# A change to a kernel

A Trainium2 kernel in raw Bass. Each change is traced through the code before it is run; then its result is given, and at the end why.

## The inputs

The reference program's inputs, by name, type and shape:

~~~text
x: float32 [2, 1024, 2048]
ctx_4096: float32 [2, 2048, 2048]
g_xattn: float32 [1]
g_ffn: float32 [1]
L0_xattn_x1_scale: float32 [1]
L0_xattn_x1_zp: float32 [1]
L0_xattn_x2_scale: float32 [1]
L0_xattn_x2_zp: float32 [1]
L0_ffn_U: float32 [2048, 512]
L0_ffn_S: float32 [512]
L0_ffn_V: float32 [2048, 512]
~~~

## The kernel

This version passes the check below.

~~~python
import concourse.bass as bass
from concourse import mybir
from contextlib import ExitStack
def gated_block_program(nc, x, ctx_in, g_xattn, g_ffn, s1, z1, s2, z2, U, S, V, out):
    f32, bf16, f16, i32 = mybir.dt.float32, mybir.dt.bfloat16, mybir.dt.float16, mybir.dt.int32
    ALU, ACT, AX = mybir.AluOpType, mybir.ActivationFunctionType, mybir.AxisListType
    P = 128
    NB, SEQ, D = x.shape
    RANK = V.shape[1]
    KT = D // P
    RT = RANK // P
    W = 512
    NQ = D // W
    TB = SEQ // P
    NT = NB * TB
    CK = 2
    CQ = KT // CK
    CB = NQ * CQ
    NST = 4
    EPS = 1e-5
    MAGIC = 1.5 * 2.0 ** 23
    XS = 2.0 ** 9
    WS = 2.0 ** 14
    HS = 2.0 ** -15
    x_rows = x.rearrange("b s d -> (b s) d")
    out_rows = out.rearrange("b s d -> (b s) d")
    ctx_k = ctx_in.rearrange("b (k p) n -> b p k n", p=P)
    V_k = V.rearrange("(k p) r -> p k r", p=P)
    U_o = U.rearrange("(o p) r -> p o r", p=P)
    es = ExitStack()
    with es:
        def sb(name, shape, dt):
            return es.enter_context(nc.sbuf_tensor(name, shape, dt))
        def sem(name):
            return es.enter_context(nc.semaphore(name))
        q2 = sb("q2", [P, NQ, KT, W], bf16)
        v_hl = sb("v_hl", [P, KT, 2, W], f16)
        u_hl = sb("u_hl", [P, NQ, RT, 2, W], f16)
        ring = sb("ring", [P, 3, D], f32)
        qT = sb("qT", [P, 2, KT, P], bf16)
        xT_hi = sb("xT_hi", [P, KT, P], f16)
        xT_lo = sb("xT_lo", [P, KT, P], f16)
        piece = sb("piece", [P, 3, W], f32)
        qn = sb("qn", [P, 2, W], bf16)
        stage = sb("stage", [P, NST, CK, W], f32)
        hT_hi = sb("hT_hi", [P, RT, P], f16)
        hT_lo = sb("hT_lo", [P, RT, P], f16)
        corr = sb("corr", [P, D], f32)
        ident_f = sb("ident_f", [P, P], f32)
        ident_b = sb("ident_b", [P, P], bf16)
        ones_f = sb("ones_f", [P, P], f32)
        ones_b = sb("ones_b", [P, P], bf16)
        par = sb("par", [P, 6], f32)
        s_col = sb("s_col", [P, RT], f32)
        const = sb("const", [P, 24], f32)
        st1 = sb("st1", [P, NQ, 6], f32)
        st2 = sb("st2", [P, 2, NQ, 6], f32)
        ln1 = sb("ln1", [P, 8], f32)
        ln2 = sb("ln2", [P, 2, 8], f32)
        r1p = sb("r1p", [P, 2, NQ], f32)
        bvec = sb("bvec", [P, 2, 2], f32)
        ssq = sb("ssq", [P, 8 + 2 * NQ], f32)
        wsc = sb("wsc", [P, 1 + NQ, 5], f32)
        us_scale = sb("us_scale", [P, NQ, RT], f32)
        cy = sb("cy", [P, NQ], f32)
        def bank(name):
            return es.enter_context(nc.psum_tensor(name, [P, W], f32))
        acc = [bank("acc0"), bank("acc1")]
        hP = bank("hP")
        yP = [bank("y0"), bank("y1")]
        T = [bank("t0"), bank("t1"), bank("t2")]
        v_raw = u_hl[:, :, :, :, :].rearrange("p n r a w -> p (n r) (a w)").bitcast(f32)
        s_all = xT_hi[:, 0:2 * RT, :].rearrange("p k w -> p (k w)").bitcast(f32)
        junk = qn[:, :, :].rearrange("p a w -> p (a w)")
        (C_R1, C_R2, C_C1, C_C2, C_MC1, C_MC2, C_F1, C_F2, C_A, C_AF1, C_AF2, C_AFF, C_TG1, C_TG2,
         C_T0, C_SMAX, C_SMIN, C_TV) = [const[:, i:i + 1] for i in range(18)]
        P_S1, P_Z1, P_S2, P_Z2, P_G1, P_G2 = [par[:, i:i + 1] for i in range(6)]
        par_in = sem("par_in")
        x_in = sem("x_in")
        stage_in = [sem(f"stage_in{i}") for i in range(NST)]
        v_in = sem("v_in")
        y_stored = sem("y_stored")
        setup_ready = sem("setup_ready")
        tanh_ready = sem("tanh_ready")
        const_step = sem("const_step")
        ctx_scaled = sem("ctx_scaled")
        ctx_round = sem("ctx_round")
        q2_ready = sem("q2_ready")
        colsum_done = sem("colsum_done")
        corr_ready = sem("corr_ready")
        ln1_step = sem("ln1_step")
        ln1_sqrt = sem("ln1_sqrt")
        ln1_agg = sem("ln1_agg")
        ln1_agg2 = sem("ln1_agg2")
        st2_ready = sem("st2_ready")
        ln2_step = sem("ln2_step")
        ln2_sqrt = sem("ln2_sqrt")
        q_relu = sem("q_relu")
        q_round = sem("q_round")
        q_ready = sem("q_ready")
        t_written = sem("t_written")
        t_read = sem("t_read")
        row_step = sem("row_step")
        xc_ready = sem("xc_ready")
        s1_done = sem("s1_done")
        x1_ready = sem("x1_ready")
        xs_ready = sem("xs_ready")
        t_hi = sem("t_hi")
        mm3_done = sem("mm3_done")
        h_evac = sem("h_evac")
        y_done = sem("y_done")
        y_ready = sem("y_ready")
        sq_done = sem("sq_done")
        norm_sum = sem("norm_sum")
        norm_step = sem("norm_step")
        norm_sqrt = sem("norm_sqrt")
        split_hi = sem("split_hi")
        split_lo = sem("split_lo")
        ut_done = sem("ut_done")
        def base(u):
            return 2 * NQ + (2 * NQ + 1) * u - (NQ if u == NT - 1 else 0)
        def x_piece(u, p):
            return base(u) + p
        def h_piece(u):
            return base(u) + NQ
        def q_piece(t, j):
            return NQ * t + j if t < 2 else base(t - 2) + NQ + 1 + j
        def s1_unit(t, n):
            b, m = t // TB, t % TB
            return NQ * TB * b + (2 * n + m if m < 2 else NQ * m + n)
        def stage_count(c):
            extra = (D // P // CK) // NST if c >= CB else 0
            return 16 * (c // NST + 1 + extra)
        NU = D // P // CK
        N_CONST = 19
        NORM_STEPS = 7
        def boundary_chunks(u):
            b, n = u // TB + 1, u % TB - (TB - 2)
            return list(range(CB * b + CQ * n, CB * b + CQ * (n + 1))) if b < NB and n >= 0 else []
        has_s1 = lambda u: u % TB not in (0, TB - 1)
        has_last = lambda u: u % TB != TB - 1
        def unit_bank(t, n):
            m = t % TB
            return (yP, acc)[n % 2][m] if m < 2 else acc[s1_unit(t, n) % 2]
        def colsum_bank(b, n):
            return acc[0] if b > 0 and n == 0 else hP
        xq = lambda t, n: ring[:, t % 3, n * W:(n + 1) * W]
        tiles_of = lambda b: (TB * b, TB * b + 1)
        block = es.enter_context(nc.Block())
        @block.gpsimd
        def _(pool):
            nc.gpsimd.memset(ident_f[:, :], 0.0)
            nc.gpsimd.memset(ident_b[:, :], 0.0)
            nc.gpsimd.memset(ones_f[:, :], 1.0)
            nc.gpsimd.memset(ones_b[:, :], 1.0).then_inc(setup_ready, 1)
            pool.wait_ge(setup_ready, 1)
            for m in (ident_f, ident_b):
                nc.gpsimd.affine_select(out=m[:, :], in_=m[:, :], compare_op=ALU.not_equal, fill=1.0,
                                        base=0, pattern=[[-1, P]], channel_multiplier=1)\
                    .then_inc(setup_ready, 1)
        @block.sync
        def _(sp):
            def load_x(t):
                if t >= 3:
                    sp.wait_ge(y_stored, 32 * (t - 2))
                if t >= 1:
                    sp.wait_ge(x_in, 16 * t)
                sp.dma_start(ring[:, t % 3, :], x_rows[t * P:(t + 1) * P, :]).then_inc(x_in, 16)
            def load_chunks(b, n, first=0, end=CQ):
                for i in range(first, end):
                    c = CB * b + CQ * n + i
                    if NST <= c < CB or c >= CB + NST:
                        sp.wait_ge(q2_ready, c - NST + 1)
                    elif c >= CB:
                        sp.wait_ge(ut_done, NQ * RT)
                    sp.dma_start(stage[:, c % NST, :, :],
                                 ctx_k[b, :, CK * i:CK * i + CK, n * W:(n + 1) * W])\
                        .then_inc(stage_in[c % NST], 16)
            load_x(0)
            for i, a in enumerate((s1, z1, s2, z2, g_xattn, g_ffn)):
                with nc.allow_non_contiguous_dma(reason="one scalar to all partitions"):
                    sp.dma_start(par[:, i:i + 1], a.rearrange("(o a) -> o a", o=1).to_broadcast([P, 1]))\
                        .then_inc(par_in, 16)
            with nc.allow_non_contiguous_dma(reason="512 scales"):
                sp.dma_start(s_col[:, :], S.rearrange("(r p) -> p r", p=P)).then_inc(par_in, 16)
            sp.dma_start(s_all, S.rearrange("(o a) -> o a", o=1).to_broadcast([P, RANK])).then_inc(par_in, 16)
            load_chunks(0, 0)
            load_x(1)
            load_chunks(0, 1)
            load_chunks(0, 2)
            for i in range(4):
                sp.dma_start(v_raw[:, 4 * i:4 * i + 4, :], V_k[:, 4 * i:4 * i + 4, :]).then_inc(v_in, 16)
            load_chunks(0, 3)
            load_x(2)
            for i in range(NU):
                if i < NST:
                    sp.wait_ge(q2_ready, CB - NST + i + 1)
                else:
                    sp.wait_ge(ut_done, RT * ((i - NST) // 2 + 1))
                sp.dma_start(stage[:, i % NST, :, :], U_o[:, CK * i:CK * i + CK, :])\
                    .then_inc(stage_in[i % NST], 16)
            for u in range(NT - 3):
                if u % TB == TB - 2:
                    load_chunks(u // TB + 1, 0)
                    load_chunks(u // TB + 1, 1, 0, NST)
                if u % TB == TB - 1:
                    load_chunks(u // TB + 1, 1, NST, CQ)
                    for n in range(2, NQ):
                        load_chunks(u // TB + 1, n)
                load_x(u + 3)
        @block.tensor
        def _(pe):
            def q_transpose(t, j):
                i = q_piece(t, j)
                pe.wait_ge(q_ready, NQ * t + j + 1)
                if i >= 3:
                    pe.wait_ge(t_read, i - 2)
                dst = T[i % 3][:, 0:W // 2].bitcast(bf16)
                for k in range(4):
                    mm = nc.tensor.transpose(dst[:, k * P:(k + 1) * P], qn[:, j % 2, k * P:(k + 1) * P], ident_b[:, :])
                mm.then_inc(t_written, 1)
            def f_transpose(i):
                pe.wait_ge(t_read, i - 2)
                for k in range(4):
                    mm = nc.tensor.transpose(T[i % 3][:, k * P:(k + 1) * P], piece[:, i % 3, k * P:(k + 1) * P],
                                             ident_f[:, :])
                mm.then_inc(t_written, 1)
            def x_transpose(u, p):
                pe.wait_ge(xs_ready, NQ * u + p + 1)
                f_transpose(x_piece(u, p))
            def colsum(b, n, k0=0, k1=KT):
                if k0 == 0 and b > 0 and n == 0:
                    pe.wait_ge(x1_ready, NQ * TB * b)
                if k0 == 0 and b > 0 and n == 1:
                    pe.wait_ge(h_evac, TB * b)
                if k0 == 0 and n > 0:
                    pe.wait_ge(corr_ready, NQ * b + n)
                for k in range(k0, k1):
                    if k % CK == 0:
                        pe.wait_ge(q2_ready, CB * b + CQ * n + k // CK + 1)
                    mm = nc.tensor.matmul(colsum_bank(b, n)[:, :], ones_b[:, :], q2[:, n, k, :],
                                          start=(k == 0), stop=(k == KT - 1))
                if k1 == KT:
                    mm.then_inc(colsum_done, 1)
            def s1_part(t, n, k0, k1):
                i, b, m = s1_unit(t, n), t // TB, t % TB
                if k0 == 0:
                    pe.wait_ge(t_read, q_piece(t, NQ - 1) + 1)
                    if m >= 2:
                        pe.wait_ge(x1_ready, i - 1)
                    elif n >= 2:
                        pe.wait_ge(x1_ready, s1_unit(t, n - 2) + 1)
                    elif b > 0 and n == 0:
                        pe.wait_ge(y_ready, NQ * TB * b)
                    elif b > 0:
                        pe.wait_ge(x1_ready, NQ * TB * b)
                        pe.wait_ge(corr_ready, NQ * b + 1)
                    if i == 8:
                        pe.wait_ge(split_lo, 2 * KT)
                for k in range(k0, k1):
                    mm = nc.tensor.matmul(unit_bank(t, n)[:, :], qT[:, t % 2, k, :], q2[:, n, k, :],
                                          start=(k == 0), stop=(k == KT - 1))
                if k1 == KT:
                    mm.then_inc(s1_done, 1)
            def mm3(u, k0=0, k1=KT):
                if k0 == 0:
                    pe.wait_ge(corr_ready, NQ * (u // TB + 1))
                    if u == 0:
                        pe.wait_ge(split_lo, KT)
                    else:
                        pe.wait_ge(h_evac, u)
                for k in range(k0, k1):
                    if k % 4 == 0:
                        pe.wait_ge(t_read, x_piece(u, k // 4) + 1)
                    nc.tensor.matmul(hP[:, :], xT_hi[:, k, :], v_hl[:, k, 0, :], start=(k == 0), stop=False)
                    nc.tensor.matmul(hP[:, :], xT_hi[:, k, :], v_hl[:, k, 1, :], start=False, stop=False)
                    mm = nc.tensor.matmul(hP[:, :], xT_lo[:, k, :], v_hl[:, k, 0, :], start=False, stop=(k == KT - 1))
                if k1 == KT:
                    mm.then_inc(mm3_done, 1)
            def mm4(u, n):
                i = NQ * u + n
                if n == 0:
                    pe.wait_ge(t_read, h_piece(u) + 1)
                if u % TB == 0 and n < 2:
                    pe.wait_ge(x1_ready, s1_unit(u + 1, 2) + 1)
                if u == 0:
                    pe.wait_ge(split_lo, KT + RT * NQ if n < 2 else KT + RT * (n + 1))
                if i >= 2:
                    pe.wait_ge(y_ready, i - 1)
                for r in range(RT):
                    nc.tensor.matmul(yP[i % 2][:, :], hT_hi[:, r, :], u_hl[:, n, r, 0, :], start=(r == 0), stop=False)
                    nc.tensor.matmul(yP[i % 2][:, :], hT_hi[:, r, :], u_hl[:, n, r, 1, :], start=False, stop=False)
                    mm = nc.tensor.matmul(yP[i % 2][:, :], hT_lo[:, r, :], u_hl[:, n, r, 0, :],
                                          start=False, stop=(r == RT - 1))
                mm.then_inc(y_done, 1)
            def pair(b):
                t0, t1 = tiles_of(b)
                if b == 0:
                    pe.wait_ge(setup_ready, 3)
                    for j in range(NQ):
                        q_transpose(t0, j)
                for n in range(NQ):
                    if b == 0 or n > 0:
                        colsum(b, n)
                    s1_part(t0, n, 0, KT)
                    if b == 0 and n == 0:
                        for j in range(NQ):
                            q_transpose(t1, j)
                    if n < NQ - 1:
                        s1_part(t1, n, 0, KT)
                    if b == 0 and n == 1:
                        pe.wait_ge(sq_done, 8)
                        nc.tensor.matmul(T[2][:, 0:8], ones_f[:, :], ssq[:, 0:8], start=True, stop=True)\
                            .then_inc(norm_sum, 1)
            def u_quarter(n):
                pe.wait_ge(sq_done, 8 + 2 * n + 2)
                if n == 0:
                    pe.wait_ge(x1_ready, s1_unit(0, NQ - 1) + 1)
                    pe.wait_ge(x1_ready, s1_unit(1, 2) + 1)
                else:
                    pe.wait_ge(norm_step, NORM_STEPS * n + 1)
                nc.tensor.matmul(acc[0][:, 0:2], ones_f[:, :], ssq[:, 8 + 2 * n:10 + 2 * n], start=True, stop=True)\
                    .then_inc(norm_sum, 1)
                for r in range(RT):
                    q = RT * n + r
                    if q >= 2:
                        pe.wait_ge(split_lo, KT + q - 1)
                    for k in range(4):
                        i = 2 * n + k // 2
                        mm = nc.tensor.transpose(yP[q % 2][:, k * P:(k + 1) * P],
                                                 stage[:, i % NST, k % 2, r * P:(r + 1) * P], ident_f[:, :])
                    mm.then_inc(ut_done, 1)
            def stage2_block(u):
                t = u + 1
                if has_s1(u):
                    for n in range(NQ - 1):
                        s1_part(t, n, 0, KT)
                        x_transpose(u, n)
                    x_transpose(u, NQ - 1)
                else:
                    if u == 0:
                        pe.wait_ge(norm_step, 1)
                    for p in range(NQ):
                        x_transpose(u, p)
                if u == 0:
                    for n in range(NQ):
                        u_quarter(n)
                        mm3(u, 4 * n, 4 * n + 4)
                else:
                    mm3(u)
                fill = None
                if has_last(u):
                    fill = lambda k0, k1: s1_part(t, NQ - 1, k0, k1)
                elif u + 1 < NT:
                    fill = lambda k0, k1: colsum(u // TB + 1, 0, k0, k1)
                if fill:
                    fill(0, KT // 2)
                pe.wait_ge(h_evac, u + 1)
                f_transpose(h_piece(u))
                if fill:
                    fill(KT // 2, KT)
                q = u + 2 < NT
                for n in range(NQ):
                    mm4(u, n)
                    if q and n < 2:
                        q_transpose(u + 2, n)
                    if q and n == 2:
                        q_transpose(u + 2, 2)
                        q_transpose(u + 2, 3)
            for b in range(NB):
                pair(b)
                for u in range(TB * b, TB * b + TB):
                    stage2_block(u)
        @block.scalar
        def _(act):
            def chunks(cs):
                for c in cs:
                    act.wait_ge(stage_in[c % NST], stage_count(c))
                    a = stage[:, c % NST, :, :]
                    nc.scalar.activation(a, a, ACT.Relu, bias=P_Z2, scale=C_R2).then_inc(ctx_scaled, 1)
            def sqrt1(t):
                act.wait_ge(ln1_step, 6 * t + 2)
                nc.scalar.activation(ln1[:, 3:4], ln1[:, 2:3], ACT.Sqrt).then_inc(ln1_sqrt, 1)
            def sqrt2(u):
                act.wait_ge(ln2_step, 6 * u + 2)
                nc.scalar.activation(ln2[:, u % 2, 3:4], ln2[:, u % 2, 2:3], ACT.Sqrt).then_inc(ln2_sqrt, 1)
            def relu(t, j):
                i = q_piece(t, j)
                act.wait_ge(ln1_step, 6 * t + 6)
                if i >= 3:
                    act.wait_ge(t_written, i - 2)
                nc.scalar.activation(piece[:, i % 3, :], xq(t, j), ACT.Relu, bias=ln1[:, 6:7], scale=ln1[:, 5:6])\
                    .then_inc(q_relu, 1)
            def centre(t, j):
                i = q_piece(t, j)
                act.wait_ge(q_round, NQ * t + j + 1)
                if NQ * t + j >= 2:
                    ip = q_piece(t, j - 2) if j >= 2 else q_piece(t - 1, j + 2)
                    act.wait_ge(t_written, ip + 1)
                if t >= 2:
                    act.wait_ge(row_step, 2 * (t - 1))
                nc.scalar.activation(qn[:, j % 2, :], piece[:, i % 3, :], ACT.Identity, bias=C_MC1,
                                     accum_out=r1p[:, t % 2, j:j + 1]).then_inc(q_ready, 1)
            def hi(i, dst):
                act.wait_ge(t_written, i + 1)
                nc.scalar.activation(dst, T[i % 3][:, :], ACT.Copy).then_inc(t_hi, 1)
            def h_out(u):
                i = h_piece(u)
                act.wait_ge(mm3_done, u + 1)
                act.wait_ge(t_written, i - 2)
                nc.scalar.activation(piece[:, i % 3, :], hP[:, :], ACT.Copy, scale=HS).then_inc(h_evac, 1)
            def square(i, src):
                if i:
                    act.wait_ge(sq_done, i)
                nc.scalar.activation(junk, src.rearrange("p k w -> p (k w)"), ACT.Square, accum_out=ssq[:, i:i + 1])\
                    .then_inc(sq_done, 1)
            def norm_root(w):
                act.wait_ge(norm_step, NORM_STEPS * w + 1)
                nc.scalar.activation(wsc[:, w, 1:2], wsc[:, w, 0:1], ACT.Sqrt).then_inc(norm_sqrt, 1)
            def v_norm():
                act.wait_ge(v_in, 64)
                for i in range(8):
                    square(i, v_raw[:, 2 * i:2 * i + 2, :])
                norm_root(0)
            def v_high(i):
                act.wait_ge(norm_step, NORM_STEPS)
                nc.scalar.activation(v_hl[:, i, 0, :], v_raw[:, i, :], ACT.Copy, scale=wsc[:, 0, 3:4])\
                    .then_inc(split_hi, 1)
            def u_quarter(n):
                for i in (2 * n, 2 * n + 1):
                    act.wait_ge(stage_in[i % NST], 16 * (CB // NST + i // NST + 1))
                    square(8 + i, stage[:, i % NST, :, :])
                norm_root(n + 1)
                act.wait_ge(norm_step, NORM_STEPS * (n + 2))
                for r in range(RT):
                    q = RT * n + r
                    act.wait_ge(split_lo, KT)
                    act.wait_ge(ut_done, q + 1)
                    nc.scalar.activation(u_hl[:, n, r, 0, :], yP[q % 2][:, :], ACT.Copy, scale=us_scale[:, n, r:r + 1])\
                        .then_inc(split_hi, 1)
            def pair(b):
                t0, t1 = tiles_of(b)
                if b == 0:
                    act.wait_ge(par_in, 16 * 8)
                    nc.scalar.activation(C_TG1, P_G1, ACT.Tanh).then_inc(tanh_ready, 1)
                    nc.scalar.activation(C_TG2, P_G2, ACT.Tanh).then_inc(tanh_ready, 1)
                    act.wait_ge(const_step, N_CONST)
                    quantise(t0)
                    chunks(range(0, CQ))
                    quantise(t1)
                    chunks(range(CQ, 3 * CQ))
                    v_norm()
                    for i in range(CQ):
                        chunks([3 * CQ + i])
                        v_high(i)
                    for i in range(CQ, KT):
                        v_high(i)
                else:
                    chunks(range(CB * b + 2 * CQ, CB * b + CB))
                sqrt2(t0)
            def quantise(t):
                sqrt1(t)
                for j in range(3):
                    relu(t, j)
                centre(t, 0)
                centre(t, 1)
                relu(t, 3)
                centre(t, 2)
                centre(t, 3)
            def stage2_block(u):
                q, t = u + 2 < NT, u + 2
                for p in range(NQ):
                    hi(x_piece(u, p), xT_hi[:, 4 * p:4 * p + 4, :].rearrange("p k w -> p (k w)"))
                if u == 0:
                    for n in range(NQ):
                        u_quarter(n)
                if q:
                    sqrt1(t)
                chunks(boundary_chunks(u)[:4])
                h_out(u)
                hi(h_piece(u), hT_hi[:, :, :].rearrange("p k w -> p (k w)"))
                if q:
                    for j in range(3):
                        relu(t, j)
                    centre(t, 0)
                    centre(t, 1)
                if has_last(u):
                    sqrt2(u + 1)
                if q:
                    relu(t, 3)
                    centre(t, 2)
                    centre(t, 3)
                chunks(boundary_chunks(u)[4:])
                for hf in range(2):
                    act.wait_ge(y_ready, NQ * u + 2 * hf + 2)
                    act.dma_start(out_rows[u * P:(u + 1) * P, hf * D // 2:(hf + 1) * D // 2],
                                  ring[:, u % 3, hf * D // 2:(hf + 1) * D // 2]).then_inc(y_stored, 16)
            for b in range(NB):
                pair(b)
                for u in range(TB * b, TB * b + TB):
                    stage2_block(u)
            act.wait_ge(y_stored, 32 * NT)
        const_steps = [0]
        @block.vector
        def _(dve):
            ts, stt, tt = nc.vector.tensor_scalar, nc.vector.scalar_tensor_tensor, nc.vector.tensor_tensor
            def step(ins):
                const_steps[0] += 1
                ins.then_inc(const_step, 1)
                dve.wait_ge(const_step, const_steps[0])
            def constants():
                dve.wait_ge(par_in, 16 * 8)
                for s, r in ((P_S1, C_R1), (P_S2, C_R2)):
                    step(nc.vector.reciprocal(r, s))
                for z, c, mc, f in ((P_Z1, C_C1, C_MC1, C_F1), (P_Z2, C_C2, C_MC2, C_F2)):
                    step(ts(C_T0, z, 0.0, 255.0, ALU.max, ALU.min))
                    step(ts(mc, C_T0, MAGIC, None, ALU.add))
                    step(ts(c, mc, MAGIC, None, ALU.subtract))
                    step(tt(f, z, c, ALU.subtract))
                    step(ts(mc, mc, -1.0, None, ALU.mult))
                dve.wait_ge(tanh_ready, 2)
                step(stt(C_A, C_TG1, P_S1, P_S2, ALU.mult, ALU.mult))
                step(stt(C_AF1, C_A, -1.0, C_F1, ALU.mult, ALU.mult))
                step(stt(C_AF2, C_A, -1.0, C_F2, ALU.mult, ALU.mult))
                step(stt(C_AFF, C_AF1, -float(D), C_F2, ALU.mult, ALU.mult))
                step(nc.vector.tensor_reduce(C_SMAX, s_all, AX.X, ALU.max))
                step(nc.vector.tensor_reduce(C_SMIN, s_all, AX.X, ALU.min))
                step(stt(C_SMAX, C_SMIN, -1.0, C_SMAX, ALU.mult, ALU.max))
            def stats1(t):
                s = 6 * t
                dve.wait_ge(x_in, 16 * (t + 1))
                if t >= 1:
                    dve.wait_ge(q_relu, NQ * t)
                for n in range(NQ):
                    ins = nc.vector.bn_stats(st1[:, n, :], xq(t, n))
                ins.then_inc(ln1_step, 1)
                dve.wait_ge(ln1_step, s + 1)
                nc.vector.bn_aggr(ln1[:, 0:2], st1[:, :, :]).then_inc(ln1_agg, 1)
                dve.wait_ge(ln1_agg, t + 1)
                ts(ln1[:, 2:3], ln1[:, 1:2], EPS, None, ALU.add).then_inc(ln1_step, 1)
                dve.wait_ge(ln1_sqrt, t + 1)
                nc.vector.reciprocal(ln1[:, 4:5], ln1[:, 3:4]).then_inc(ln1_step, 1)
                dve.wait_ge(ln1_step, s + 3)
                stt(ln1[:, 7:8], ln1[:, 4:5], ln1[:, 2:3], ln1[:, 4:5], ALU.mult, ALU.mult).then_inc(ln1_step, 1)
                dve.wait_ge(ln1_step, s + 4)
                ts(ln1[:, 7:8], ln1[:, 7:8], -0.5, 1.5, ALU.mult, ALU.add).then_inc(ln1_agg2, 1)
                dve.wait_ge(ln1_agg2, 2 * t + 1)
                stt(ln1[:, 5:6], ln1[:, 4:5], C_R1, ln1[:, 7:8], ALU.mult, ALU.mult).then_inc(ln1_step, 1)
                dve.wait_ge(ln1_step, s + 5)
                stt(ln1[:, 7:8], ln1[:, 0:1], -1.0, ln1[:, 5:6], ALU.mult, ALU.mult).then_inc(ln1_agg2, 1)
                dve.wait_ge(ln1_agg2, 2 * t + 2)
                tt(ln1[:, 6:7], ln1[:, 7:8], P_Z1, ALU.add).then_inc(ln1_step, 1)
            def stats2(u):
                s, v = 6 * u, ln2[:, u % 2, :]
                dve.wait_ge(st2_ready, s1_unit(u, NQ - 1) + 1)
                nc.vector.bn_aggr(v[:, 0:2], st2[:, u % 2, :, :]).then_inc(ln2_step, 1)
                dve.wait_ge(ln2_step, s + 1)
                ts(v[:, 2:3], v[:, 1:2], EPS, None, ALU.add).then_inc(ln2_step, 1)
                dve.wait_ge(ln2_sqrt, u + 1)
                nc.vector.reciprocal(v[:, 4:5], v[:, 3:4]).then_inc(ln2_step, 1)
                dve.wait_ge(ln2_step, s + 3)
                stt(v[:, 7:8], v[:, 4:5], v[:, 2:3], v[:, 4:5], ALU.mult, ALU.mult).then_inc(ln2_step, 1)
                dve.wait_ge(ln2_step, s + 4)
                ts(v[:, 6:7], v[:, 7:8], -0.5, 1.5, ALU.mult, ALU.add).then_inc(ln2_step, 1)
                dve.wait_ge(ln2_step, s + 5)
                stt(v[:, 5:6], v[:, 4:5], XS, v[:, 6:7], ALU.mult, ALU.mult).then_inc(ln2_step, 1)
            def chunk(c):
                b, n, i = c // CB, c % CB // CQ, c % CQ
                a = stage[:, c % NST, :, :]
                dve.wait_ge(ctx_scaled, c + 1)
                ts(a, a, 255.0, MAGIC, ALU.min, ALU.add).then_inc(ctx_round, 1)
                dve.wait_ge(ctx_round, c + 1)
                if b > 0 and i == 0:
                    dve.wait_ge(s1_done, s1_unit(TB * b - 1, n) + 1)
                ts(q2[:, n, CK * i:CK * i + CK, :], a, C_MC2, None, ALU.add).then_inc(q2_ready, 1)
            def column_correction(b, n):
                dve.wait_ge(colsum_done, NQ * b + n + 1)
                ts(corr[:, n * W:(n + 1) * W], colsum_bank(b, n)[:, :], C_AF1, C_AFF, ALU.mult, ALU.add).then_inc(corr_ready, 1)
            def row_correction(t):
                dve.wait_ge(q_ready, NQ * (t + 1))
                nc.vector.tensor_reduce(bvec[:, t % 2, 0:1], r1p[:, t % 2, :], AX.X, ALU.add).then_inc(row_step, 1)
                dve.wait_ge(row_step, 2 * t + 1)
                tt(bvec[:, t % 2, 1:2], bvec[:, t % 2, 0:1], C_AF2, ALU.mult).then_inc(row_step, 1)
            def x1_unit(t, n):
                i = s1_unit(t, n)
                dve.wait_ge(row_step, 2 * t + 2)
                dve.wait_ge(q_relu, NQ * (t + 1))
                dve.wait_ge(corr_ready, NQ * (t // TB) + n + 1)
                stt(xq(t, n), xq(t, n), bvec[:, t % 2, 1:2], corr[:, n * W:(n + 1) * W], ALU.add, ALU.add)\
                    .then_inc(xc_ready, 1)
                dve.wait_ge(xc_ready, i + 1)
                dve.wait_ge(s1_done, i + 1)
                stt(xq(t, n), unit_bank(t, n)[:, :], C_A, xq(t, n), ALU.mult, ALU.add).then_inc(x1_ready, 1)
                dve.wait_ge(x1_ready, i + 1)
                nc.vector.bn_stats(st2[:, t % 2, n, :], xq(t, n)).then_inc(st2_ready, 1)
            def norm_piece(u, p):
                i = x_piece(u, p)
                if p == 0:
                    dve.wait_ge(ln2_step, 6 * u + 6)
                dve.wait_ge(t_written, i - 2)
                ts(piece[:, i % 3, :], xq(u, p), ln2[:, u % 2, 0:1], ln2[:, u % 2, 5:6], ALU.subtract, ALU.mult)\
                    .then_inc(xs_ready, 1)
            def lo(u, p):
                if p < NQ:
                    i, k = x_piece(u, p), slice(4 * p, 4 * p + 4)
                    h, l = xT_hi[:, k, :], xT_lo[:, k, :]
                else:
                    i, h, l = h_piece(u), hT_hi[:, :, :], hT_lo[:, :, :]
                flat = lambda a: a.rearrange("p k w -> p (k w)")
                dve.wait_ge(t_hi, 5 * u + p + 1)
                tt(flat(l), T[i % 3][:, :], flat(h), ALU.subtract).then_inc(t_read, 1)
            def round_piece(t, j):
                i = q_piece(t, j)
                dve.wait_ge(q_relu, NQ * t + j + 1)
                ts(piece[:, i % 3, :], piece[:, i % 3, :], 255.0, MAGIC, ALU.min, ALU.add).then_inc(q_round, 1)
            def qT_piece(t, j):
                i = q_piece(t, j)
                dve.wait_ge(t_written, i + 1)
                nc.vector.tensor_copy(qT[:, t % 2, 4 * j:4 * j + 4, :].rearrange("p k w -> p (k w)"),
                                      T[i % 3][:, 0:W // 2].bitcast(bf16)).then_inc(t_read, 1)
            def y_unit(u, n):
                i = NQ * u + n
                dve.wait_ge(y_done, i + 1)
                stt(xq(u, n), yP[i % 2][:, :], cy[:, n:n + 1], xq(u, n), ALU.mult, ALU.add).then_inc(y_ready, 1)
            def quantise(t):
                stats1(t)
                for j in range(3):
                    round_piece(t, j)
                qT_piece(t, 0)
                round_piece(t, 3)
                for j in range(1, NQ):
                    qT_piece(t, j)
                row_correction(t)
            def pair(b):
                t0, t1 = tiles_of(b)
                if b == 0:
                    quantise(t0)
                    for c in range(CQ):
                        chunk(c)
                    quantise(t1)
                ahead = 1 if b == 0 else 2
                for n in range(NQ):
                    if b == 0 and n == 2:
                        v_norm()
                    for i in range(CQ):
                        if n + ahead < NQ:
                            chunk(CB * b + CQ * (n + ahead) + i)
                        if i == CQ // 2 and (b == 0 or n > 0):
                            column_correction(b, n)
                        if b == 0 and n >= 2:
                            v_low(CQ * (n - 2) + i)
                    x1_unit(t0, n)
                    if n < NQ - 1:
                        x1_unit(t1, n)
                stats2(t0)
            def norm(w, sums, factor):
                s, v = NORM_STEPS * w, wsc[:, w, :]
                dve.wait_ge(norm_sum, w + 1)
                nc.vector.tensor_reduce(v[:, 0:1], sums, AX.X, ALU.add).then_inc(norm_step, 1)
                dve.wait_ge(norm_sqrt, w + 1)
                ts(v[:, 1:2], v[:, 1:2], factor, 1e-30, ALU.mult, ALU.max).then_inc(norm_step, 1)
                dve.wait_ge(norm_step, s + 2)
                ts(v[:, 2:3].bitcast(i32), v[:, 1:2].bitcast(i32), 0x7F800000, None, ALU.bitwise_and)\
                    .then_inc(norm_step, 1)
                dve.wait_ge(norm_step, s + 3)
                nc.vector.reciprocal(v[:, 3:4], v[:, 2:3]).then_inc(norm_step, 1)
                dve.wait_ge(norm_step, s + 4)
                ts(v[:, 3:4], v[:, 3:4], WS, None, ALU.mult).then_inc(norm_step, 1)
                dve.wait_ge(norm_step, s + 5)
            def v_norm():
                norm(0, T[2][:, 0:8], 1.0)
                ts(C_TV, wsc[:, 0, 2:3], 1.0 / (XS * HS * WS * WS), None, ALU.mult).then_inc(norm_step, 1)
                dve.wait_ge(norm_step, NORM_STEPS - 1)
                tt(C_TV, C_TV, C_TG2, ALU.mult).then_inc(norm_step, 1)
                dve.wait_ge(norm_step, NORM_STEPS)
            def v_low(i):
                dve.wait_ge(split_hi, i + 1)
                stt(v_hl[:, i, 1, :], v_raw[:, i, :], wsc[:, 0, 3:4], v_hl[:, i, 0, :], ALU.mult, ALU.subtract)\
                    .then_inc(split_lo, 1)
            def u_quarter(n):
                w = n + 1
                norm(w, acc[0][:, 0:2], C_SMAX)
                tt(cy[:, n:n + 1], wsc[:, w, 2:3], C_TV, ALU.mult).then_inc(norm_step, 1)
                ts(us_scale[:, n, :], s_col[:, :], wsc[:, w, 3:4], None, ALU.mult).then_inc(norm_step, 1)
                dve.wait_ge(norm_step, NORM_STEPS * (w + 1))
                for r in range(RT):
                    q = RT * n + r
                    dve.wait_ge(split_hi, KT + q + 1)
                    stt(u_hl[:, n, r, 1, :], yP[q % 2][:, :], us_scale[:, n, r:r + 1], u_hl[:, n, r, 0, :],
                        ALU.mult, ALU.subtract).then_inc(split_lo, 1)
            def stage2_block(u):
                q, t = u + 2 < NT, u + 2
                cs = boundary_chunks(u)
                for p in range(3):
                    norm_piece(u, p)
                for p in range(NQ):
                    if has_s1(u) and p < 3:
                        x1_unit(u + 1, p)
                    lo(u, p)
                    if p == 0:
                        norm_piece(u, 3)
                if u == 0:
                    for n in range(NQ):
                        u_quarter(n)
                if q:
                    stats1(t)
                for c in cs[:4]:
                    chunk(c)
                lo(u, NQ)
                if q:
                    for j in range(3):
                        round_piece(t, j)
                if has_last(u):
                    x1_unit(u + 1, NQ - 1)
                    stats2(u + 1)
                elif u + 1 < NT:
                    column_correction(u // TB + 1, 0)
                for n in range(NQ):
                    y_unit(u, n)
                    if q and n < 2:
                        qT_piece(t, n)
                    if q and n == 0:
                        round_piece(t, 3)
                    if q and n == 2:
                        qT_piece(t, 2)
                        qT_piece(t, 3)
                    for c in cs[4 + n:5 + n]:
                        chunk(c)
                if q:
                    row_correction(t)
            constants()
            for b in range(NB):
                pair(b)
                for u in range(TB * b, TB * b + TB):
                    stage2_block(u)
_INS = ['x', 'ctx_4096', 'g_xattn', 'g_ffn', 'L0_xattn_x1_scale', 'L0_xattn_x1_zp', 'L0_xattn_x2_scale',
        'L0_xattn_x2_zp', 'L0_ffn_U', 'L0_ffn_S', 'L0_ffn_V']
_OUTS = [((2, 1024, 2048), 'float32')]
def kernel(**inputs):
    import numpy as _np
    import concourse.bacc as _bacc
    from concourse import mybir as _mybir
    from concourse.bass_utils import run_bass_kernel_spmd as _run
    nc = _bacc.Bacc("TRN2", target_bir_lowering=False, num_devices=1)
    arrays, args = {}, []
    for name in _INS:
        a = _np.ascontiguousarray(inputs[name])
        arrays[f"in_{name}_dram"] = a
        args.append(nc.dram_tensor(f"in_{name}_dram", a.shape, _mybir.dt.from_np(a.dtype), kind="ExternalInput").ap())
    for i, (shape, dtype) in enumerate(_OUTS):
        dt = _mybir.dt.from_np(_np.dtype(dtype))
        args.append(nc.dram_tensor(f"out_{i}_dram", shape, dt, kind="ExternalOutput").ap())
    gated_block_program(nc, *args)
    r = _run(nc, [arrays], core_ids=[0])
    return r.results[0]["out_0_dram"]
~~~

## The check

Each version is built for the chip and then run in the instruction-level simulator with its race detector on. The run must end, and the outputs must be finite and agree with the reference within bounds. A version can fail by a data race, a semaphore race, a deadlock, NaN or inf, wrong values, a read of memory that it has not written, or a refusal by the build. The simulator fills memory that was never written with NaN and refuses most reads of bytes that still belong to an earlier tile.

## Change 1, to the kernel above

~~~diff
--- before.py
+++ after.py
@@ -77,6 +77,7 @@
         P_S1, P_Z1, P_S2, P_Z2, P_G1, P_G2 = [par[:, i:i + 1] for i in range(6)]
         par_in = sem("par_in")
         x_in = sem("x_in")
+        s_in = sem("s_in")
         stage_in = [sem(f"stage_in{i}") for i in range(NST)]
         v_in = sem("v_in")
         y_stored = sem("y_stored")
@@ -132,7 +133,7 @@
             extra = (D // P // CK) // NST if c >= CB else 0
             return 16 * (c // NST + 1 + extra)
         NU = D // P // CK
-        N_CONST = 19
+        N_CONST = 16
         NORM_STEPS = 7
         def boundary_chunks(u):
             b, n = u // TB + 1, u % TB - (TB - 2)
@@ -176,20 +177,20 @@
                     sp.dma_start(stage[:, c % NST, :, :],
                                  ctx_k[b, :, CK * i:CK * i + CK, n * W:(n + 1) * W])\
                         .then_inc(stage_in[c % NST], 16)
-            load_x(0)
             for i, a in enumerate((s1, z1, s2, z2, g_xattn, g_ffn)):
                 with nc.allow_non_contiguous_dma(reason="one scalar to all partitions"):
                     sp.dma_start(par[:, i:i + 1], a.rearrange("(o a) -> o a", o=1).to_broadcast([P, 1]))\
                         .then_inc(par_in, 16)
             with nc.allow_non_contiguous_dma(reason="512 scales"):
                 sp.dma_start(s_col[:, :], S.rearrange("(r p) -> p r", p=P)).then_inc(par_in, 16)
-            sp.dma_start(s_all, S.rearrange("(o a) -> o a", o=1).to_broadcast([P, RANK])).then_inc(par_in, 16)
+            load_x(0)
             load_chunks(0, 0)
             load_x(1)
             load_chunks(0, 1)
-            load_chunks(0, 2)
             for i in range(4):
                 sp.dma_start(v_raw[:, 4 * i:4 * i + 4, :], V_k[:, 4 * i:4 * i + 4, :]).then_inc(v_in, 16)
+            sp.dma_start(s_all, S.rearrange("(o a) -> o a", o=1).to_broadcast([P, RANK])).then_inc(s_in, 16)
+            load_chunks(0, 2)
             load_chunks(0, 3)
             load_x(2)
             for i in range(NU):
@@ -302,17 +303,17 @@
                 for n in range(NQ):
                     if b == 0 or n > 0:
                         colsum(b, n)
+                    if b == 0 and n == 2:
+                        pe.wait_ge(sq_done, 8)
+                        nc.tensor.matmul(T[2][:, 0:8], ones_f[:, :], ssq[:, 0:8], start=True, stop=True)\
+                            .then_inc(norm_sum, 1)
                     s1_part(t0, n, 0, KT)
                     if b == 0 and n == 0:
                         for j in range(NQ):
                             q_transpose(t1, j)
                     if n < NQ - 1:
                         s1_part(t1, n, 0, KT)
-                    if b == 0 and n == 1:
-                        pe.wait_ge(sq_done, 8)
-                        nc.tensor.matmul(T[2][:, 0:8], ones_f[:, :], ssq[:, 0:8], start=True, stop=True)\
-                            .then_inc(norm_sum, 1)
-            def u_quarter(n):
+            def u_norm(n):
                 pe.wait_ge(sq_done, 8 + 2 * n + 2)
                 if n == 0:
                     pe.wait_ge(x1_ready, s1_unit(0, NQ - 1) + 1)
@@ -321,7 +322,8 @@
                     pe.wait_ge(norm_step, NORM_STEPS * n + 1)
                 nc.tensor.matmul(acc[0][:, 0:2], ones_f[:, :], ssq[:, 8 + 2 * n:10 + 2 * n], start=True, stop=True)\
                     .then_inc(norm_sum, 1)
-                for r in range(RT):
+            def u_transpose(n, rs):
+                for r in rs:
                     q = RT * n + r
                     if q >= 2:
                         pe.wait_ge(split_lo, KT + q - 1)
@@ -343,9 +345,14 @@
                     for p in range(NQ):
                         x_transpose(u, p)
                 if u == 0:
+                    u_norm(0)
                     for n in range(NQ):
-                        u_quarter(n)
-                        mm3(u, 4 * n, 4 * n + 4)
+                        u_transpose(n, (0, 1))
+                        mm3(u, 4 * n, 4 * n + 2)
+                        if n + 1 < NQ:
+                            u_norm(n + 1)
+                        u_transpose(n, (2, 3))
+                        mm3(u, 4 * n + 2, 4 * n + 4)
                 else:
                     mm3(u)
                 fill = None
@@ -399,6 +406,8 @@
                     act.wait_ge(t_written, ip + 1)
                 if t >= 2:
                     act.wait_ge(row_step, 2 * (t - 1))
+                if t == 2 and j < 2:
+                    act.wait_ge(sq_done, 8 + 2 * NQ)
                 nc.scalar.activation(qn[:, j % 2, :], piece[:, i % 3, :], ACT.Identity, bias=C_MC1,
                                      accum_out=r1p[:, t % 2, j:j + 1]).then_inc(q_ready, 1)
             def hi(i, dst):
@@ -417,20 +426,15 @@
             def norm_root(w):
                 act.wait_ge(norm_step, NORM_STEPS * w + 1)
                 nc.scalar.activation(wsc[:, w, 1:2], wsc[:, w, 0:1], ACT.Sqrt).then_inc(norm_sqrt, 1)
-            def v_norm():
-                act.wait_ge(v_in, 64)
-                for i in range(8):
-                    square(i, v_raw[:, 2 * i:2 * i + 2, :])
-                norm_root(0)
             def v_high(i):
                 act.wait_ge(norm_step, NORM_STEPS)
                 nc.scalar.activation(v_hl[:, i, 0, :], v_raw[:, i, :], ACT.Copy, scale=wsc[:, 0, 3:4])\
                     .then_inc(split_hi, 1)
-            def u_quarter(n):
+            def u_squares(n):
                 for i in (2 * n, 2 * n + 1):
                     act.wait_ge(stage_in[i % NST], 16 * (CB // NST + i // NST + 1))
                     square(8 + i, stage[:, i % NST, :, :])
-                norm_root(n + 1)
+            def u_high(n):
                 act.wait_ge(norm_step, NORM_STEPS * (n + 2))
                 for r in range(RT):
                     q = RT * n + r
@@ -441,42 +445,59 @@
             def pair(b):
                 t0, t1 = tiles_of(b)
                 if b == 0:
-                    act.wait_ge(par_in, 16 * 8)
+                    act.wait_ge(par_in, 16 * 7)
                     nc.scalar.activation(C_TG1, P_G1, ACT.Tanh).then_inc(tanh_ready, 1)
                     nc.scalar.activation(C_TG2, P_G2, ACT.Tanh).then_inc(tanh_ready, 1)
                     act.wait_ge(const_step, N_CONST)
-                    quantise(t0)
-                    chunks(range(0, CQ))
-                    quantise(t1)
-                    chunks(range(CQ, 3 * CQ))
-                    v_norm()
+                    quantise(t0, range(0, CQ))
+                    quantise(t1, range(CQ, 2 * CQ))
+                    act.wait_ge(v_in, 64)
+                    act.wait_ge(t_written, q_piece(t1, NQ - 1) + 1)
                     for i in range(CQ):
+                        chunks([2 * CQ + i])
+                        square(i, v_raw[:, 2 * i:2 * i + 2, :])
+                    chunks([3 * CQ, 3 * CQ + 1])
+                    norm_root(0)
+                    for i in range(2, CQ):
+                        v_high(2 * i - 4)
+                        v_high(2 * i - 3)
                         chunks([3 * CQ + i])
-                        v_high(i)
-                    for i in range(CQ, KT):
+                    for i in range(2 * CQ - 4, KT):
                         v_high(i)
                 else:
                     chunks(range(CB * b + 2 * CQ, CB * b + CB))
                 sqrt2(t0)
-            def quantise(t):
+            def quantise(t, cs):
+                chunks(cs[0:2])
                 sqrt1(t)
+                chunks(cs[2:3])
                 for j in range(3):
                     relu(t, j)
+                chunks(cs[3:4])
                 centre(t, 0)
                 centre(t, 1)
+                chunks(cs[4:5])
                 relu(t, 3)
                 centre(t, 2)
+                chunks(cs[5:6])
                 centre(t, 3)
+                chunks(cs[6:8])
             def stage2_block(u):
                 q, t = u + 2 < NT, u + 2
                 for p in range(NQ):
                     hi(x_piece(u, p), xT_hi[:, 4 * p:4 * p + 4, :].rearrange("p k w -> p (k w)"))
                 if u == 0:
+                    u_squares(0)
+                    norm_root(1)
                     for n in range(NQ):
-                        u_quarter(n)
+                        if n + 1 < NQ:
+                            u_squares(n + 1)
+                        u_high(n)
+                        if n + 1 < NQ:
+                            norm_root(n + 2)
                 if q:
                     sqrt1(t)
-                chunks(boundary_chunks(u)[:4])
+                chunks(boundary_chunks(u)[:5])
                 h_out(u)
                 hi(h_piece(u), hT_hi[:, :, :].rearrange("p k w -> p (k w)"))
                 if q:
@@ -490,7 +511,7 @@
                     relu(t, 3)
                     centre(t, 2)
                     centre(t, 3)
-                chunks(boundary_chunks(u)[4:])
+                chunks(boundary_chunks(u)[5:])
                 for hf in range(2):
                     act.wait_ge(y_ready, NQ * u + 2 * hf + 2)
                     act.dma_start(out_rows[u * P:(u + 1) * P, hf * D // 2:(hf + 1) * D // 2],
@@ -509,7 +530,7 @@
                 ins.then_inc(const_step, 1)
                 dve.wait_ge(const_step, const_steps[0])
             def constants():
-                dve.wait_ge(par_in, 16 * 8)
+                dve.wait_ge(par_in, 16 * 7)
                 for s, r in ((P_S1, C_R1), (P_S2, C_R2)):
                     step(nc.vector.reciprocal(r, s))
                 for z, c, mc, f in ((P_Z1, C_C1, C_MC1, C_F1), (P_Z2, C_C2, C_MC2, C_F2)):
@@ -523,6 +544,8 @@
                 step(stt(C_AF1, C_A, -1.0, C_F1, ALU.mult, ALU.mult))
                 step(stt(C_AF2, C_A, -1.0, C_F2, ALU.mult, ALU.mult))
                 step(stt(C_AFF, C_AF1, -float(D), C_F2, ALU.mult, ALU.mult))
+            def largest_s():
+                dve.wait_ge(s_in, 16)
                 step(nc.vector.tensor_reduce(C_SMAX, s_all, AX.X, ALU.max))
                 step(nc.vector.tensor_reduce(C_SMIN, s_all, AX.X, ALU.min))
                 step(stt(C_SMAX, C_SMIN, -1.0, C_SMAX, ALU.mult, ALU.max))
@@ -622,33 +645,48 @@
                 i = NQ * u + n
                 dve.wait_ge(y_done, i + 1)
                 stt(xq(u, n), yP[i % 2][:, :], cy[:, n:n + 1], xq(u, n), ALU.mult, ALU.add).then_inc(y_ready, 1)
-            def quantise(t):
+            def quantise(t, cs):
                 stats1(t)
+                chunk(cs[0])
+                if t > 0:
+                    column_correction(0, 0)
+                chunk(cs[1])
+                chunk(cs[2])
                 for j in range(3):
                     round_piece(t, j)
+                chunk(cs[3])
                 qT_piece(t, 0)
+                chunk(cs[4])
                 round_piece(t, 3)
-                for j in range(1, NQ):
-                    qT_piece(t, j)
+                qT_piece(t, 1)
+                qT_piece(t, 2)
+                chunk(cs[5])
+                qT_piece(t, 3)
                 row_correction(t)
+                chunk(cs[6])
+                chunk(cs[7])
             def pair(b):
                 t0, t1 = tiles_of(b)
                 if b == 0:
-                    quantise(t0)
-                    for c in range(CQ):
-                        chunk(c)
-                    quantise(t1)
+                    quantise(t0, range(0, CQ))
+                    quantise(t1, range(CQ, 2 * CQ))
                 ahead = 1 if b == 0 else 2
                 for n in range(NQ):
+                    for i in range(CQ):
+                        if b == 0 and n == 1 and i == 4:
+                            largest_s()
+                        if b == 0 and n == 2 and i == 2:
+                            v_norm()
+                        if b == 0 and n == 2 and i >= 2:
+                            v_low(2 * i - 4)
+                            v_low(2 * i - 3)
+                        if n + ahead < NQ and (b, n) != (0, 0):
+                            chunk(CB * b + CQ * (n + ahead) + i)
+                        if i == 1 and n > 0:
+                            column_correction(b, n)
                     if b == 0 and n == 2:
-                        v_norm()
-                    for i in range(CQ):
-                        if n + ahead < NQ:
-                            chunk(CB * b + CQ * (n + ahead) + i)
-                        if i == CQ // 2 and (b == 0 or n > 0):
-                            column_correction(b, n)
-                        if b == 0 and n >= 2:
-                            v_low(CQ * (n - 2) + i)
+                        for i in range(2 * CQ - 4, KT):
+                            v_low(i)
                     x1_unit(t0, n)
                     if n < NQ - 1:
                         x1_unit(t1, n)
@@ -677,12 +715,13 @@
                 dve.wait_ge(split_hi, i + 1)
                 stt(v_hl[:, i, 1, :], v_raw[:, i, :], wsc[:, 0, 3:4], v_hl[:, i, 0, :], ALU.mult, ALU.subtract)\
                     .then_inc(split_lo, 1)
-            def u_quarter(n):
+            def u_norm(n):
                 w = n + 1
                 norm(w, acc[0][:, 0:2], C_SMAX)
                 tt(cy[:, n:n + 1], wsc[:, w, 2:3], C_TV, ALU.mult).then_inc(norm_step, 1)
                 ts(us_scale[:, n, :], s_col[:, :], wsc[:, w, 3:4], None, ALU.mult).then_inc(norm_step, 1)
                 dve.wait_ge(norm_step, NORM_STEPS * (w + 1))
+            def u_low(n):
                 for r in range(RT):
                     q = RT * n + r
                     dve.wait_ge(split_hi, KT + q + 1)
@@ -691,8 +730,9 @@
             def stage2_block(u):
                 q, t = u + 2 < NT, u + 2
                 cs = boundary_chunks(u)
-                for p in range(3):
-                    norm_piece(u, p)
+                if u % TB == 0:
+                    for p in range(3):
+                        norm_piece(u, p)
                 for p in range(NQ):
                     if has_s1(u) and p < 3:
                         x1_unit(u + 1, p)
@@ -700,11 +740,14 @@
                     if p == 0:
                         norm_piece(u, 3)
                 if u == 0:
+                    u_norm(0)
                     for n in range(NQ):
-                        u_quarter(n)
+                        u_low(n)
+                        if n + 1 < NQ:
+                            u_norm(n + 1)
                 if q:
                     stats1(t)
-                for c in cs[:4]:
+                for c in cs[:5]:
                     chunk(c)
                 lo(u, NQ)
                 if q:
@@ -716,6 +759,9 @@
                 elif u + 1 < NT:
                     column_correction(u // TB + 1, 0)
                 for n in range(NQ):
+                    if n == NQ - 1 and (u + 1) % TB:
+                        for p in range(3):
+                            norm_piece(u + 1, p)
                     y_unit(u, n)
                     if q and n < 2:
                         qT_piece(t, n)
@@ -724,7 +770,7 @@
                     if q and n == 2:
                         qT_piece(t, 2)
                         qT_piece(t, 3)
-                    for c in cs[4 + n:5 + n]:
+                    for c in cs[5 + n:6 + n]:
                         chunk(c)
                 if q:
                     row_correction(t)
~~~

### Trace

1. The diff, hunk by hunk.
   - New semaphore `s_in`; `N_CONST` goes from 19 to 16.
   - SP: `load_x(0)` follows the scalar loads. `s_all` (over `xT_hi`) moves behind V, ahead of `load_chunks(0, 2)`.
   - PE: the V norm matmul into `T[2]` moves to n=2. The U quarter splits into `u_norm`/`u_transpose`, with half pieces of `mm3` between (`acc[0]`, `yP`, `hP`).
   - ACT: `centre` gains a `sq_done` wait. V squares interleave with chunks 16..23 and `v_high` with chunks 26..31. `quantise` takes chunks. `u_squares` runs a quarter ahead. Boundary chunks split 5/3.
   - DVE: chunks sit inside `quantise`; `largest_s`, `v_norm`, `v_low` and the column corrections move; U splits; three `norm_piece` calls for u+1 move ahead of `y_unit(u, 3)`.

2. Constants. `constants()` steps 2 + 2*5 + 4 = 16, which equals `N_CONST`. `largest_s` makes 17..19 and waits after each. `par_in` now receives 6 + 1 DMAs = 112 = 16*7, so `s_col` is covered. `s_all` has its own `s_in` with a wait of 16. Does `hi` overwrite `s_all` before the reductions? `hi(8)` needs `t_written` 9, PE needs `xs_ready` 1, and DVE issues that `norm_piece` after `largest_s` and its waits. Closed.

3. First quantise, tile 0. ACT: chunks 0, 1, sqrt, 2, relu 0..2, 3, centre 0, 1, 4, relu 3, centre 2, 5, centre 3, 6, 7. DVE: stats, chunks 0..2, round 0..2, 3, qT0, 4, round 3, qT1, qT2, 5, qT3, row, 6, 7. Is there a cycle? Load 4 needs `q2_ready` 1, load 5 needs 2, load 6 needs 3, load 7 needs 4; each comes from a DVE chunk issued earlier than the one waiting. `qT_piece(0, 2)` needs centre 2, ahead of ACT's chunk 5. No cycle.

4. Tile 1. `column_correction(0, 0)` after chunk 8 waits `colsum_done` 1; PE needs `q2_ready` 8 and the tile 0 transposes, all earlier. Loads 12..15 need `q2_ready` 9..12, chunks 8..11. DVE chunk 11 precedes qT0, and ACT's 15 is last. `relu(1, 3)` (i=7) needs `t_written` 5, the transpose of `qn` piece (1,0) after `s1_part(0, 0)`, which needs `t_read` 4. No cycle.

5. V squares. `junk` is all of `qn`. Could a square overwrite a `qn` that PE still reads? ACT waits `t_written` 8 (`q_piece(1, 3)` = 7), so all transposes are done. V sits behind load 15, which needs `q2_ready` 12: satisfied. `s_in` comes before load 16, so DVE at n=1, i=4 finds it coming. Does the moved matmul hit a live `T[2]`? Piece 5 was its tenant; PE waited `t_read` 8 for `s1_part(1, 0)`. The next tenant is piece 8, behind `norm_step` 1, the reduction's completion. Closed.

6. DVE n=2: chunks 24, 25, `column_correction(0, 2)` (PE `colsum(0, 2)` needs `q2_ready` 24), then `v_norm`. PE issues the norm matmul directly after that colsum, with `sq_done` 8 from ACT's squares. ACT: chunks 24, 25, `norm_root(0)`, then v_high 0, 1, chunk 26. DVE: v_low 0, 1, chunk 26; at i=7, 10 and 11 with chunk 31; then 12..15. Both sides cover 0..15 in order. The Trainium skill's same-engine read-after-write hazard is met by the `norm_step` waits kept inside `norm`.

7. U quarters. PE: norm 0, transposes q=0,1, mm3 k=0,1, norm 1, q=2,3. Can norm 1 overwrite `acc[0]` before DVE's read? It waits `norm_step` 8, the first reduction of w=1. Its `sq_done` 12 comes from `u_squares(1)`, issued before `u_high(0)`, on stage slots 2, 3 already loaded. q=2 waits `split_lo` 17, from `u_low(0)` after `u_high(0)` r=0. No cycle.

8. Middle and last quarters. `u_squares(2)` reads loads 4, 5, which need `ut_done` 4; ACT has by then finished `u_high(0)`, which itself needed `ut_done` 4. `u_squares(3)` needs loads 6, 7, `ut_done` 8, likewise after `u_high(1)`. Does load 4 overwrite a slot still being squared? `ut_done` 4 follows PE's `sq_done` 10. Load 6 follows `sq_done` 12. `stage_in[0]` counts are 144 and 160, as waited. `u_transpose(n)` always follows the `sq_done` wait of `u_norm(n)`.

9. `mm3` pieces: k=0,1, 2,3, ..., 14,15 form one group in `hP`; start only at k=0, stop at 15. The `k % 4 == 0` `t_read` wait falls on 0, 4, 8, 12 and covers k+2, k+3. Transposes and norms use other banks. By the PSUM page, `first_mm` clears only its own bank, so `hP` keeps its sum. After the last norm, `s1_part(2, 0)` waits `split_lo` 32, past the read of `acc[0]`.

10. `qn` after U: `centre(2, 0)` waits `sq_done` 16, the last square; centres 2, 3 follow that wait on the same engine. `ssq` columns written ahead (10, 11) are disjoint from those read (8, 9).

11. Moved `norm_piece`, u=0: pieces 17, 18, 19 use slots 2, 0, 1, held before by q pieces 14, 15, 16. Could DVE overwrite one that `centre` still reads? The waits are `t_written` 15, 16, 17. q transposes need `q_ready`, so the centres have finished. Does it deadlock? `qT_piece(2, 3)` at n=2 has already waited for 17. Statistics: `ln2_step` 12 comes from `stats2(1)` above the loop; the x1 writes were waited through `x1_ready` and `st2_ready`.

12. Middle, u=6: next tile 7 is prepared early; u=7 skips since 8 % 8 = 0, and u=8 prepares its own. Last, u=14: base(15) = 139, waits 137, 138, 139; the last is the h piece 138, already transposed. `xs_ready` order stays p=3 of u, then 0..2 of u+1.

13. Boundary: u=6, chunks 32..36, then 37, 38, 39 at n=0..2, the same sequence on ACT and DVE. Load 36 needs `q2_ready` 33. Load 44 at u=7 needs 41, behind `load_x(9)`, which needs tile 6's stores, completed by ACT at the end of block 6. In pair(1) the earlier correction needs `q2_ready` 48 for n=1 and 56 for n=2, both produced before it.

14. Nothing found fails. The riskiest access is the early `norm_piece(u + 1, p)` write into `piece`, closed by `dve.wait_ge(t_written, i - 2)`; next is the `qn` scratch, closed by the added `t_written` and `sq_done` waits. The forecast is a pass.

Verdict before the run: it passes the check (chance of passing: 88 in 100).

### Result

The version passed the check.

## Why change 1 passed

A near version failed with a data race:

~~~text
RaceCondition: Single-core race (core 0)
WRITE(qn) without proper synchronization with prior op READ(qn) which is PE instruction #57, but this WRITE is only synchronized with PE instructions through #56.
Prior Instruction I-340 :  PE Matmult wait:S[t_read]>=4 out=[dt.bfloat16@t0_set:[[1024, 128], [1, 128]]] in=[dt.bfloat16@ident_b_set:[[128, 128], [1, 128]], dt.bfloat16@qn_set:[[1024, 128], [1, 128]]] start_tensor_calc=True stop_tensor_calc=True is_transpose=True tile_size=(128, 128) tile_position=(0, 0) 
[cut]
~~~

From that version to this one:

~~~diff
--- before.py
+++ after.py
@@ -407,4 +407,6 @@
                 if t >= 2:
                     act.wait_ge(row_step, 2 * (t - 1))
+                if t == 2 and j < 2:
+                    act.wait_ge(sq_done, 8 + 2 * NQ)
                 nc.scalar.activation(qn[:, j % 2, :], piece[:, i % 3, :], ACT.Identity, bias=C_MC1,
                                      accum_out=r1p[:, t % 2, j:j + 1]).then_inc(q_ready, 1)
@@ -451,4 +453,5 @@
                     quantise(t1, range(CQ, 2 * CQ))
                     act.wait_ge(v_in, 64)
+                    act.wait_ge(t_written, q_piece(t1, NQ - 1) + 1)
                     for i in range(CQ):
                         chunks([2 * CQ + i])
@@ -671,4 +674,6 @@
                 for n in range(NQ):
                     for i in range(CQ):
+                        if b == 0 and n == 1 and i == 4:
+                            largest_s()
                         if b == 0 and n == 2 and i == 2:
                             v_norm()
@@ -736,5 +741,4 @@
                         norm_piece(u, 3)
                 if u == 0:
-                    largest_s()
                     u_norm(0)
                     for n in range(NQ):
~~~

The place most easily broken is the reuse of `qn` as `junk` for the V squares. PE must finish transposing tile 1 first, and the line that ensures it is `act.wait_ge(t_written, q_piece(t1, NQ - 1) + 1)`, a wait for 8.

The near version lacks that line. Its message names I-340, a transpose that reads `qn`, writes `t0` and waits for `t_read` 4. That is piece 6, `q_piece(1, 2)`.

The count agrees. Before it stand 16 transposes for tile 0, 16 colsum matmuls, 16 of `s1_part(0, 0)` and 8 transposes for pieces 4 and 5: 56, so it is PE #57. ACT's last direct wait was `t_written` 6, in `centre(1, 3)`. The writer is not named; it is likely `square(0, ...)`.

In the passing kernel all of tile 1's quantising preceded DVE's chunk 8. Load 12 needs `q2_ready` 9, so ACT's later chunks carried the order past `qT_piece(1, 3)`. After interleaving, ACT's chunk 16 depends only on `q2_ready` 13, that is chunk 12, which DVE issues after `qT_piece(1, 0)`.

The deciding rule, that a write must be synchronised with an earlier read of the same bytes by another engine, comes from the message.

On a chip. No chip run of this version is shown, and a pass in the simulator leaves that open.

The trace in hindsight. The forecast was right. Step 5 decided it: it asks whether a square could overwrite a `qn` that PE still reads, and closes it with the `t_written` wait of 8, which the near version's race confirms. Step 14 ranks the early `norm_piece` above this scratch use; its waits of 15, 16 and 17 at the first tile recount correctly, and the only failure shown lies in the second-ranked place. The simulator's pass settles the open doubts on deadlock in steps 3, 4, 7, 8 and 13 for the simulator alone. No step rested on left-out lines.

To carry over. When chunk work is interleaved into an earlier phase, recheck each scratch alias such as `junk` over `qn`: find the last read on another engine and the wait that reaches it, since the old order may have come only through semaphores of the moved work.
